# A change to a kernel

A Trainium2 kernel in raw Bass. Each change is traced through the code before it is run; then its result is given, and at the end why.

## The inputs

From the reference program:

~~~python
kernel_name = 'mk_hybrid_d1_jaxref_r8_55ced4'
~~~

The reference program's inputs, by name, type and shape:

~~~text
L0_attn_a_x: float32 [8, 256, 256]
L0_attn_a_nu_log: float32 [32]
L0_attn_a_theta_log: float32 [32]
L0_attn_a_B_re: float32 [32, 256]
L0_attn_a_B_im: float32 [32, 256]
L0_attn_a_C_re: float32 [256, 32]
L0_attn_a_C_im: float32 [256, 32]
L0_attn_a_D: float32 [256]
L0_attn_b_Wq: float32 [256, 256]
L0_attn_b_bq: float32 [256]
L0_attn_b_Wk: float32 [256, 256]
L0_attn_b_bk: float32 [256]
L0_attn_b_Wv: float32 [256, 256]
L0_attn_b_bv: float32 [256]
L0_attn_b_Wo: float32 [256, 256]
L0_attn_b_bo: float32 [256]
L0_ffn_W_up: float32 [1024, 256]
L0_ffn_W_gate: float32 [1024, 256]
L0_ffn_W_down: float32 [256, 1024]
~~~

## The kernel

This version passes the check below. Parts that the changes do not touch are left out, as marked.

~~~python
import concourse.bass as bass
from concourse import mybir
from contextlib import ExitStack
def hybrid_block_kernel(nc, x, nu, theta, b_maps, c_maps, dvec,
                        wq, bq, wk, bk, wv, bv, wo, bo, w_up, w_gate, w_down, out):
    F32, F16, BF16, I32 = mybir.dt.float32, mybir.dt.float16, mybir.dt.bfloat16, mybir.dt.int32
    ALU, ACT, AX = mybir.AluOpType, mybir.ActivationFunctionType, mybir.AxisListType
    P = 128
    B, T, D = x.shape
    TT = T // P
    KD = D // P
    FE = w_up.shape[1]
    NE = FE // P
    H = 16
    HD = D // H
    HT = P // HD
    NST = c_maps.shape[0] // 4
    HG = 4
    NG = H // HG
    SLOT = HG * T + HG * P
    CR = 6 * HD
    LN_EPS, Q_EPS = 1e-5, 1e-8
    UP = 2.0 ** 11
    KHID = 0.25 / (UP * UP)
    NEG = -1.0e30
    ROUND = 12582912.0
    ROUND16 = 192.0
    TWO_PI = 6.283185
    BF16_ONES = 1.0 + 0x3F80 * 2.0 ** -23
    Q_PART = (0, 1, 2, 0, 0, 1)
    K_PART = (0, 1, 0, 1, 2, 0)
    NORM_SCALE = (1.0, UP, 1.0, UP)
    ctx = ExitStack()
    with ctx:
        def sb(name, shape, dt):
            return ctx.enter_context(nc.sbuf_tensor(name, shape, dt))
        def sem(name):
            return ctx.enter_context(nc.semaphore(name))
# ... lines 39 to 80 left out
        x2b = sb("x2b", [P, TT, D], F32)
        x3 = sb("x3", [P, TT, D], F32)
        x4 = sb("x4", [P, TT, D], F32)
        xd = sb("xd", [P, TT, D], F32)
# ... lines 85 to 92 left out
        rec = sb("rec", [P, 4, T], F32)
# ... lines 94 to 104 left out
        v_s = sb("v_s", [P, TT, H, 2 * HD], F32)
# ... lines 106 to 121 left out
        ffn_ps = [ctx.enter_context(nc.psum_tensor(f"ffn_ps{n}", [P, 2, T], F32)) for n in range(3)]
        att_ps = ctx.enter_context(nc.psum_tensor("att_ps", [P, 3, 512], F32))
        att_side = ctx.enter_context(nc.psum_tensor("att_side", [P, 512], F32))
        ffn_side = ctx.enter_context(nc.psum_tensor("ffn_side", [P, 512], F32))
# ... lines 126 to 174 left out
        s_v = sem("v_done")
# ... lines 176 to 188 left out
        s_msk = sem("masked")
# ... lines 190 to 193 left out
        s_on = sem("heads_normalised")
        s_oT = sem("attention_ready")
        s_xbo = sem("bias_added")
        s_wo = sem("wo_done")
# ... lines 198 to 204 left out
        def head(g, slot):
            return g // 2 * (H // 2) + 2 * slot + g % 2
        N2 = 2 * NG
        ST = 16 * (len(Q_PART) + len(K_PART))
# ... lines 209 to 221 left out
        def settled(eng):
            eng.nop(nofuse=True)
# ... lines 224 to 264 left out
            def store(q):
                sp.wait_ge(s_res[1], q + 1)
                sp.dma_start(o_v[q], x4[:, :, :]).then_inc(s_out, 16)
            def first_trip():
                load_x(2)
                sp.wait_ge(s_ones, 1)
                sp.wait_ge(s_quant[1], NE // 2)
                sp.dma_start(k_st[1][CR:CR + 3], k_even[CR:CR + 3]).then_inc(s_odd, 16)
                first_stacks()
# ... lines 274 to 277 left out
            def trip(b, odd, load=True):
                if load:
                    load_x(b + 3)
                max_rows(b, odd)
                sp.wait_ge(s_lt, b * N2)
                settled(sp)
                stacks(b + 1, 1 - odd)
                store(b - 1)
                sp.wait_ge(s_out, b * 16)
                settled(sp)
            def last_trip(b, odd):
                max_rows(b, odd)
                store(b - 1)
                sp.wait_ge(s_out, b * 16)
# ... lines 292 to 305 left out
        def _(pool):
            g = nc.gpsimd
            n = [0]
            def link(ins):
                n[0] += 1
                ins.then_inc(s_pprep, 1)
                pool.wait_ge(s_pprep, n[0])
            g.iota(steps_i[:, :], pattern=[[1, T]], base=0, channel_multiplier=0)
            g.memset(expo[:, 0:1], -0.5)
# ... lines 315 to 319 left out
            def norm_rstd(n_, q):
                pool.wait_ge(s_mv[n_], q + 1)
                settled(pool)
                g.tensor_scalar(vs[:, n_], mv[:, n_, :, 1], LN_EPS, NORM_SCALE[n_] ** -2,
                                ALU.add, ALU.mult).then_inc(s_vs[n_], 1)
                pool.wait_ge(s_vs[n_], q + 1)
                g.tensor_tensor(rstd[:, n_], vs[:, n_], expo[:, 0:1].to_broadcast([P, TT]),
                                ALU.pow).then_inc(s_rstd[n_], 1)
            def skip_scale(q):
                for t in range(TT):
                    pool.wait_ge(s_h[0], q * TT + t + 1)
                    g.tensor_tensor(xd[:, t], h[0][:, t], d_b[:, :], ALU.mult).then_inc(s_dh, 1)
            def skip_add(q):
                for t in range(TT):
                    pool.wait_ge(s_dh, q * TT + t + 1)
                    g.tensor_tensor(xd[:, t], xd[:, t], xin[:, t], ALU.add).then_inc(s_xd, 1)
            def skip(q, apart=False):
                skip_scale(q)
                if apart:
                    pool.wait_ge(s_rec, q * 2 + 2)
                skip_add(q)
            def hidden_low(f, q, u):
                pool.wait_ge(s_hhi[f], q * (NE // 2) + u + 1)
                g.tensor_tensor(hid_lo[:, 2 * u:2 * u + 2], hid[:, u % 2], hid_hi[:, 2 * u:2 * u + 2],
                                ALU.subtract).then_inc(s_hlo[f], 1)
            def add_bias(q, first):
                pool.wait_ge(s_res[0], q + 1)
                if not first:
                    pool.wait_ge(s_x3, q)
                for t in range(TT):
                    ins = g.tensor_tensor(x2b[:, t], x2[:, t], bo_b[:, :], ALU.add)
                ins.then_inc(s_xbo, 1)
            def mask(q, k):
                v = pexp[:, k % 2]
                for m, blocks in enumerate((v[:, 0:HG * T].rearrange("p (h q) -> p h q", h=HG)[:, :, 0:P],
                                            v[:, HG * T:SLOT].rearrange("p (h q) -> p h q", h=HG))):
                    pool.wait_ge(s_exp, q * N2 + 2 * k + m + 1)
                    settled(pool)
                    g.affine_select(out=blocks, in_=blocks, compare_op=ALU.is_ge, fill=0.0, base=0,
                                    pattern=[[0, HG], [1, P]], channel_multiplier=-1).then_inc(s_msk, 1)
            g.memset(ones[:, :], 1.0)
            g.memset(ident_b[:, :], 0.0)
            link(g.memset(causal[:, :], 0.0))
            g.affine_select(out=ident_b[:, :], in_=ident_b[:, :], compare_op=ALU.not_equal, fill=1.0, base=0,
                            pattern=[[-1, P]], channel_multiplier=1)
            g.affine_select(out=causal[:, :], in_=causal[:, :], compare_op=ALU.is_ge, fill=NEG, base=0,
                            pattern=[[-1, P]], channel_multiplier=1).then_inc(s_const, 1)
            g.memset(v_s[:, :, :, :], 1.0).then_inc(s_const, 1)
            pool.wait_ge(s_omg, 1)
            g.tensor_tensor(col[:, 5:6], col[:, 4:5], expo[:, 1:2], ALU.pow).then_inc(s_gam, 1)
            norm_rstd(0, 0)
            pool.wait_ge(s_maps, 16 * len(maps))
            skip(0, apart=True)
            norm_rstd(1, 0)
            def first_trip():
                hidden_low(0, 0, 0)
                norm_rstd(0, 1)
                for u in range(1, NE // 2):
                    hidden_low(0, 0, u)
                skip_scale(1)
                pool.wait_ge(s_rec, 3)
                skip_add(1)
                norm_rstd(2, 0)
                norm_rstd(1, 1)
                pool.wait_ge(s_first, 8)
                add_bias(0, first=True)
                hidden_low(0, 1, 0)
                norm_rstd(0, 2)
                skip_scale(2)
            def second_trip():
                for u in range(1, NE // 2):
                    hidden_low(0, 1, u)
                pool.wait_ge(s_rec, 6)
                skip_add(2)
                norm_rstd(2, 1)
                norm_rstd(1, 2)
                mask(0, 0)
                mask(0, 1)
                norm_rstd(0, 3)
                mask(0, 2)
                mask(0, 3)
                skip(3)
                hidden_low(0, 2, 0)
            def trip(b, rec=True, load=True):
                norm_rstd(3, b - 1)
                hidden_low(0, b + 1, 1)
                add_bias(b, first=False)
                hidden_low(0, b + 1, 2)
                hidden_low(0, b + 1, 3)
                norm_rstd(2, b + 1)
                if rec:
                    norm_rstd(1, b + 2)
                hidden_low(1, b - 1, 0)
                mask(b, 0)
                hidden_low(1, b - 1, 1)
                mask(b, 1)
                mask(b, 2)
                mask(b, 3)
                if load:
                    norm_rstd(0, b + 3)
                hidden_low(1, b - 1, 2)
                hidden_low(1, b - 1, 3)
                if load:
                    skip(b + 3)
                if rec:
                    hidden_low(0, b + 2, 0)
            def last_trip(b):
                norm_rstd(3, b - 1)
                add_bias(b, first=False)
                hidden_low(1, b - 1, 0)
                mask(b, 0)
                mask(b, 1)
                hidden_low(1, b - 1, 1)
                mask(b, 2)
                mask(b, 3)
                hidden_low(1, b - 1, 2)
                hidden_low(1, b - 1, 3)
            first_trip()
            second_trip()
            with nc.gpsimd.Fori(1, B - 3) as b:
                trip(b)
            trip(B - 3, load=False)
            trip(B - 2, load=False, rec=False)
            last_trip(B - 1)
            norm_rstd(3, B - 1)
            for u in range(NE // 2 - 1):
                hidden_low(1, B - 1, u)
        @block.scalar
        def _(act):
            a = nc.scalar
            def copy_hT(n, q, src=None):
                act.wait_ge(s_tr[n], q + 1)
                dst = hT[n] if n in hT else hT_hi[n]
                src = side[n] if src is None else src
                a.copy(dst[:, :, :], src[:, :].rearrange("p (k t) -> p k t", k=KD)).then_inc(s_hi[n], 1)
            def tanh(f, q, u):
                act.wait_ge(s_ug[f], q * NE + 2 * u + 1)
                if u >= 2:
                    act.wait_ge(s_up1[f], q * (NE // 2) + u - 1)
                a.activation(th[:, u % 2], ffn_ps[2 * u % 3][:, :], ACT.Tanh,
                             scale=k_tanh[:, 0:1]).then_inc(s_th[f], 1)
            def high(f, q, u):
                act.wait_ge(s_hid[f], q * (NE // 2) + u + 1)
                a.copy(hid_hi[:, 2 * u:2 * u + 2], hid[:, u % 2]).then_inc(s_hhi[f], 1)
            def swiglu(f, q, us):
                for u in us:
                    tanh(f, q, u)
                    if u:
                        high(f, q, u - 1)
            def biased(q, m):
                act.wait_ge(s_qk, q * 2 + m + 1)
                for t in range(KD):
                    ins = a.activation(qk[:, m * KD + t], att_ps[:, m, t * T:(t + 1) * T], ACT.Identity,
                                       bias=(bq4, bk_c)[m][:, t:t + 1], scale=(HD ** -0.5, 1.0)[m])
                ins.then_inc(s_qkb, 1)
            def max_turned(q):
                act.wait_ge(s_mt, q + 1)
                a.copy(nmax_t[:, :], att_side[0:3 * H, 0:P].bitcast(BF16)).then_inc(s_ms, 1)
            def exp(q, k):
                if k >= 2:
                    act.wait_ge(s_pv, q * NG + k - 1)
                for m, (c0, c1, src) in enumerate((
                        (0, HG * T, att_ps[:, 0:2, :].rearrange("p a b -> p (a b)")),
                        (HG * T, SLOT, att_ps[:, 2, :]))):
                    act.wait_ge(s_lt, q * N2 + 2 * k + m + 1)
                    a.activation(pexp[:, k % 2, c0:c1], src, ACT.Exp).then_inc(s_exp, 1)
            def copy_heads(q):
                act.wait_ge(s_pv, q * NG + 2)
                a.copy(uT[:, :], att_side[:, :]).then_inc(s_uc, 1)
            act.wait_ge(s_nu, 32)
            a.activation(col[:, 0:1], nu_c[:, :], ACT.Exp)
            a.activation(col[:, 1:2], th_c[:, :], ACT.Exp).then_inc(s_theta, 1)
            act.wait_ge(s_mag, 1)
            a.activation(col[:, 3:4], col[:, 2:3], ACT.Exp).then_inc(s_theta, 1)
            act.wait_ge(s_theta, 2)
            a.activation(col[:, 14:15], col[:, 3:4], ACT.Sin)
            copy_hT(0, 0)
            act.wait_ge(s_phase, 1)
            a.activation(sin_t[:, :], turn[:, 0], ACT.Sin, scale=TWO_PI)
            act.wait_ge(s_phase, 2)
            a.activation(cos_t[:, :], turn[:, 1], ACT.Sin, scale=TWO_PI).then_inc(s_sin, 1)
            def magnitudes(m):
                act.wait_ge(s_wf[m], 16)
                a.activation(absw[m], w_f[m][:, :], ACT.Abs, accum_out=wsum[:, m:m + 1]).then_inc(s_abs, 1)
            def sign(m, u):
                c = FE // 2
                a.activation(signs[m][:, u * c:(u + 1) * c], w_f[m][:, u * c:(u + 1) * c],
                             ACT.Sign).then_inc(s_sgn[m], 1)
            magnitudes(0)
            a.activation(signs[0], w_f[0][:, :], ACT.Sign).then_inc(s_sgn[0], 1)
            magnitudes(1)
            a.activation(signs[1], w_f[1][:, :], ACT.Sign).then_inc(s_sgn[1], 1)
            magnitudes(2)
            copy_hT(1, 0)
            act.wait_ge(s_tab, 1)
            a.activation(col[:, 13:14], k_tanh[:, 0:1], ACT.Tanh)
            sign(2, 0)
            sign(2, 1)
            def first_trip():
                tanh(0, 0, 0)
                sign(2, 2)
                sign(2, 3)
                tanh(0, 0, 1)
                high(0, 0, 0)
                tanh(0, 0, 2)
                high(0, 0, 1)
                tanh(0, 0, 3)
                high(0, 0, 2)
                copy_hT(0, 1)
                high(0, 0, 3)
                act.wait_ge(s_w, 16 * len(att_weights))
                a.activation(bq4[:, :], bq_c[:, :], ACT.Copy, scale=HD ** -0.5).then_inc(s_bq, 1)
                act.wait_ge(s_bq, 1)
                copy_hT(2, 0)
                biased(0, 0)
                biased(0, 1)
                copy_hT(1, 1)
                tanh(0, 1, 0)
                tanh(0, 1, 1)
                high(0, 1, 0)
# ... lines 540 to 559 left out
            def trip(b, rec=True):
                if rec:
                    copy_hT(0, b + 2)
                tanh(0, b + 1, 2)
                high(0, b + 1, 1)
                tanh(0, b + 1, 3)
                copy_hT(3, b - 1)
                high(0, b + 1, 2)
                high(0, b + 1, 3)
                act.wait_ge(s_dn[0], b + 2)
                tanh(1, b - 1, 0)
                copy_hT(2, b + 1)
                tanh(1, b - 1, 1)
                max_turned(b)
                biased(b + 1, 0)
                high(1, b - 1, 0)
                biased(b + 1, 1)
                if rec:
                    copy_hT(1, b + 2)
                exp(b, 0)
                tanh(1, b - 1, 2)
                high(1, b - 1, 1)
                exp(b, 1)
                tanh(1, b - 1, 3)
                exp(b, 2)
                high(1, b - 1, 2)
                copy_heads(b)
                exp(b, 3)
                high(1, b - 1, 3)
                if rec:
                    tanh(0, b + 2, 0)
                    tanh(0, b + 2, 1)
                    act.wait_ge(s_dn[1], b)
                    high(0, b + 2, 0)
            def last_trip(b):
                copy_hT(3, b - 1)
                max_turned(b)
                tanh(1, b - 1, 0)
                tanh(1, b - 1, 1)
                exp(b, 0)
                exp(b, 1)
                tanh(1, b - 1, 2)
                exp(b, 2)
                exp(b, 3)
                tanh(1, b - 1, 3)
# ... lines 605 to 614 left out
        def _(dve):
# ... lines 616 to 621 left out
            def moments(m, q, src):
                for t in range(TT):
                    ins = v.bn_stats(stats[:, m, t], src[:, t])
                ins.then_inc(s_st0[m], 1)
                dve.wait_ge(s_st0[m], q + 1)
                settled(dve)
                for t in range(TT):
                    ins = v.bn_aggr(mv[:, m, t], stats[:, m, t])
                ins.then_inc(s_mv[m], 1)
            def normalise(m, q, src):
                dve.wait_ge(s_rstd[m], q + 1)
                for t in range(TT):
                    v.tensor_scalar(h[m][:, t], src[:, t], mv[:, m, t, 0:1], rstd[:, m, t:t + 1],
                                          ALU.subtract, ALU.mult).then_inc(s_h[m], 1)
            def low(m, q, src=None):
                dve.wait_ge(s_hi[m], q + 1)
                src = side[m] if src is None else src
                v.tensor_tensor(hT_lo[m][:, :, :], src[:, :].rearrange("p (k t) -> p k t", k=KD),
                                hT_hi[m][:, :, :], ALU.subtract).then_inc(s_lo[m], 1)
            def states(q):
                dve.wait_ge(s_bu, q + 1)
                lo, hi = slice(0, 2 * NST), slice(2 * NST, P)
                v.scalar_tensor_tensor(rec[lo, 0], att_side[lo, 0:T], col[lo, 5:6], cos_t[lo, :], ALU.mult, ALU.mult)
                v.scalar_tensor_tensor(rec[lo, 1], att_side[hi, 0:T], col[lo, 12:13], sin_t[lo, :], ALU.mult,
                                       ALU.mult).then_inc(s_rot, 1)
                dve.wait_ge(s_rot, q * 2 + 1)
                v.tensor_tensor(rec[lo, 2], rec[lo, 0], rec[lo, 1], ALU.add).then_inc(s_rot, 1)
                dve.wait_ge(s_rot, q * 2 + 2)
                v.tensor_tensor_scan(rec[lo, 3], decay[lo, :], rec[lo, 2], 0.0, ALU.mult, ALU.add).then_inc(s_rec, 1)
# ... lines 651 to 655 left out
            def recurrence(q):
                states(q)
                rotate_back(q)
# ... lines 659 to 664 left out
            def hidden(f, q, ks):
                for k in ks:
                    u = k // 2
                    if k % 2 == 0:
                        dve.wait_ge(s_th[f], q * (NE // 2) + u + 1)
                        if u >= 2:
                            dve.wait_ge(s_hlo[f], q * (NE // 2) + u - 1)
                        v.scalar_tensor_tensor(up1[:, u % 2], th[:, u % 2], 1.0, ffn_ps[k % 3][:, :],
                                               ALU.add, ALU.mult).then_inc(s_up1[f], 1)
                    else:
                        dve.wait_ge(s_ug[f], q * NE + k + 1)
                        dve.wait_ge(s_up1[f], q * (NE // 2) + u + 1)
                        v.scalar_tensor_tensor(hid[:, u % 2], up1[:, u % 2], KHID, ffn_ps[k % 3][:, :],
                                               ALU.mult, ALU.mult).then_inc(s_hid[f], 1)
            def ffn_residual(f, q, src, dst):
                dve.wait_ge(s_dn[f], q + 1)
                v.scalar_tensor_tensor(dst[:, :, :].rearrange("p t d -> p (t d)"), ffn_side[:, :], k_down[:, 1:2],
                                       src[:, :, :].rearrange("p t d -> p (t d)"),
                                       ALU.mult, ALU.add).then_inc(s_res[f], 1)
            def take_v(q):
                dve.wait_ge(s_v, q + 1)
                for t in range(TT):
                    ins = v.tensor_tensor(v_s[:, t, :, 0:HD],
                                          att_ps[:, 2, t * D:(t + 1) * D].rearrange("p (h d) -> p h d", h=H),
                                          bv_b[:, :].rearrange("p (h d) -> p h d", h=H), ALU.add)
                ins.then_inc(s_vr, 1)
# ... lines 691 to 700 left out
            def part0(q):
                dve.wait_ge(s_qkb, q * 2 + 2)
                v.tensor_copy(parts[:, 0], qk[:, :, :]).then_inc(s_p0, 1)
            def part1(q):
                dve.wait_ge(s_r1, q)
                v.tensor_copy(parts[:, 1], qk_r[:, :, :]).then_inc(s_p1, 1)
            def rest1(q):
                dve.wait_ge(s_p0, q)
                v.tensor_tensor(qk_r[:, :, :], qk[:, :, :], parts[:, 0], ALU.subtract).then_inc(s_r1, 1)
            def part2(q):
                dve.wait_ge(s_p1, q)
                v.tensor_tensor(parts[:, 2], qk_r[:, :, :], parts[:, 1], ALU.subtract).then_inc(s_p2, 1)
            def row_max(q, g):
                hs = slice(head(g, 0), head(g, HG - 1) + 1, 2)
                dve.wait_ge(s_s, q * N2 + 2 * g + 1)
                v.tensor_reduce(nmax[:, 1, hs], att_ps[:, 0:2, :].rearrange("p a (h k) -> p (a h) k", k=T), AX.X,
                                ALU.max, negate=True).then_inc(s_max, 1)
                dve.wait_ge(s_s, q * N2 + 2 * g + 2)
                v.tensor_reduce(nmax[:, 0, hs], att_ps[:, 2, :].rearrange("p (h k) -> p h k", k=P), AX.X,
                                ALU.max, negate=True).then_inc(s_max, 1)
# ... lines 721 to 729 left out
            def normalise_heads(q, half):
                if half == 0:
                    dve.wait_ge(s_uc, q + 1)
                    src = uT
                else:
                    dve.wait_ge(s_pv, q * NG + NG)
                    src = att_side
                v.transpose(heads_t[:, half], src[:, :]).then_inc(s_ut, 1)
                dve.wait_ge(s_ut, q * 2 + half + 1)
                u = heads_t[:, half].rearrange("p (g b e) -> p g b e", g=2, e=2 * HD)
                v.reciprocal(rsum[:, half], u[:, :, :, HD]).then_inc(s_rs, 1)
                dve.wait_ge(s_rs, q * 2 + half + 1)
                v.tensor_tensor(o[:, half].rearrange("p (b g d) -> p g b d", g=2, d=HD), u[:, :, :, 0:HD],
                                rsum[:, half].unsqueeze(3).to_broadcast([P, 2, T // 32, HD]), ALU.mult).then_inc(s_on, 1)
                dve.wait_ge(s_on, q * 2 + half + 1)
                v.transpose(oT[:, half], o[:, half]).then_inc(s_oT, 1)
            def turn_last(q, i, half, gs, src):
                dve.wait_ge(s_pv, q * NG + 2 + i)
                cols = slice(gs.start * T, gs.stop * T)
                v.transpose(heads_t[:, half, cols], src).then_inc(s_ut, 1)
                dve.wait_ge(s_ut, q * 2 + i + 1)
                u = heads_t[:, half].rearrange("p (g b e) -> p g b e", g=2, e=2 * HD)[:, gs]
                v.reciprocal(rsum[:, half, gs], u[:, :, :, HD]).then_inc(s_rs, 1)
                dve.wait_ge(s_rs, q * 2 + i + 1)
                v.tensor_tensor(o[:, half].rearrange("p (b g d) -> p g b d", g=2, d=HD)[:, gs], u[:, :, :, 0:HD],
                                rsum[:, half, gs].unsqueeze(3).to_broadcast([P, gs.stop - gs.start, T // 32, HD]),
                                ALU.mult).then_inc(s_on, 1)
            def turn_back_last(q, i, half):
                dve.wait_ge(s_on, q * 2 + i + 1)
                v.transpose(oT[:, half], o[:, half]).then_inc(s_oT, 1)
            def high_here(q, u):
                dve.wait_ge(s_hid[1], q * (NE // 2) + u + 1)
                v.tensor_copy(hid_hi[:, 2 * u:2 * u + 2], hid[:, u % 2]).then_inc(s_hhi[1], 1)
            def residual3(q, dst):
                dve.wait_ge(s_wo, q + 1)
                dve.wait_ge(s_xbo, q + 1)
                v.tensor_tensor(dst[:, :, :].rearrange("p t d -> p (t d)"), att_side[:, :],
                                x2b[:, :, :].rearrange("p t d -> p (t d)"), ALU.add).then_inc(s_x3, 1)
                dve.wait_ge(s_x3, q + 1)
# ... lines 769 to 786 left out
            link(v.tensor_scalar(turn[:, 0], steps[:, :], col[:, 9:10], None, ALU.mult))
            normalise(0, 0, xin)
            link(v.tensor_scalar(turn[:, 1], turn[:, 0], ROUND, ROUND, ALU.add, ALU.subtract))
            link(v.tensor_tensor(turn[:, 2], turn[:, 0], turn[:, 1], ALU.subtract))
# ... lines 791 to 808 left out
            def quantise(m, us):
                for u in us:
                    dve.wait_ge(s_sgn[m], u + 1 if m == 2 else 1)
                    if m == 2:
                        out, at = wd_q[:, 2 * u:2 * u + 2], slice(2 * u, 2 * u + 2)
                        mag, sgn_w = (t.rearrange("p (k e) -> p k e", e=D)[:, at] for t in (absw[m], signs[m]))
                    else:
                        at = slice(2 * P * u, 2 * P * (u + 1))
                        out = (wu_q, wg_q)[m][:, :, at]
                        mag, sgn_w = (t.rearrange("p (k e) -> p k e", e=FE)[:, :, at] for t in (absw[m], signs[m]))
                    v.scalar_tensor_tensor(out, mag, whalf[:, m:m + 1], sgn_w, ALU.is_gt,
                                           ALU.mult).then_inc(s_quant[m], 1)
            recurrence(0)
            threshold(0)
            v.tensor_scalar(k_tanh[:, :], wscale[:, 0:1], 0.5 / UP, None, ALU.mult).then_inc(s_tab, 1)
            quantise(0, (0,))
            residual1(0)
            moments(1, 0, x1)
            quantise(0, (1, 2))
            normalise(1, 0, x1)
            quantise(0, (3,))
            threshold(1)
            quantise(1, (0,))
            low(1, 0)
            quantise(1, (1, 2, 3))
            dve.wait_ge(s_tot, 3)
            link(v.tensor_scalar(wscale[:, 2:3], att_ps[:, 2, 0:1], 1.0 / (D * FE), Q_EPS, ALU.mult, ALU.add))
            link(v.tensor_scalar(whalf[:, 2:3], wscale[:, 2:3], 0.5, None, ALU.mult))
            def first_trip():
                hidden(0, 0, (0, 1))
                dve.wait_ge(s_x, 32)
                moments(0, 1, xin)
                hidden(0, 0, (2, 3, 4, 5))
                normalise(0, 1, xin)
                hidden(0, 0, (6, 7))
                quantise(2, range(NE // 2))
                states(1)
                link(v.tensor_scalar(k_down[:, 0:1], wscale[:, 0:1], wscale[:, 1:2], 2.0, ALU.mult, ALU.mult))
                link(v.tensor_scalar(k_down[:, 1:2], k_down[:, 0:1], wscale[:, 2:3], None, ALU.mult))
                ffn_residual(0, 0, x1, x2)
                dve.wait_ge(s_res[0], 1)
                moments(2, 0, x2)
                rotate_back(1)
                normalise(2, 0, x2)
                residual1(1)
                moments(1, 1, x1)
                normalise(1, 1, x1)
                first_parts(0)
                low(1, 1)
                first_parts(1)
                hidden(0, 1, (0, 1))
                take_v(0)
                dve.wait_ge(s_x, 48)
                moments(0, 2, xin)
                hidden(0, 1, (2, 3))
                normalise(0, 2, xin)
            def second_trip():
                hidden(0, 1, (4, 5, 6, 7))
                recurrence(2)
                row_max(0, 0)
                dve.wait_ge(s_xbo, 1)
                ffn_residual(0, 1, x1, x2)
                dve.wait_ge(s_res[0], 2)
                moments(2, 1, x2)
                row_max(0, 1)
                normalise(2, 1, x2)
                row_max(0, 2)
                residual1(2)
                row_max(0, 3)
                max_parts(0)
                moments(1, 2, x1)
                dve.wait_ge(s_x, 64)
                moments(0, 3, xin)
                normalise(1, 2, x1)
                low(1, 2)
                part0(1)
                rest1(1)
                hidden(0, 2, (0,))
                part1(1)
                part2(1)
                hidden(0, 2, (1,))
                normalise(0, 3, xin)
                normalise_heads(0, 0)
                hidden(0, 2, (2,))
                normalise_heads(0, 1)
                take_v(1)
                hidden(0, 2, (3,))
                residual3(0, x3)
            def trip(b, rec=True, load=True):
                moments(3, b - 1, x3)
                row_max(b, 0)
                normalise(3, b - 1, x3)
                hidden(0, b + 1, (4,))
                row_max(b, 1)
                hidden(0, b + 1, (5,))
                low(3, b - 1)
                hidden(0, b + 1, (6, 7))
                row_max(b, 2)
                if rec:
                    states(b + 2)
                dve.wait_ge(s_xbo, b + 1)
                ffn_residual(0, b + 1, x1, x2)
                dve.wait_ge(s_res[0], b + 2)
                moments(2, b + 1, x2)
                if rec:
                    rotate_back(b + 2)
                normalise(2, b + 1, x2)
                row_max(b, 3)
                max_parts(b)
                if rec:
                    residual1(b + 2)
                    moments(1, b + 2, x1)
                hidden(1, b - 1, (0, 1))
                if rec:
                    normalise(1, b + 2, x1)
                hidden(1, b - 1, (2, 3))
                part0(b + 1)
                if rec:
                    low(1, b + 2)
                hidden(1, b - 1, (4,))
                rest1(b + 1)
                hidden(1, b - 1, (5,))
                part1(b + 1)
                hidden(1, b - 1, (6, 7))
                part2(b + 1)
                if load:
                    dve.wait_ge(s_x, b * 16 + 64)
                    moments(0, b + 3, xin)
                normalise_heads(b, 0)
                normalise_heads(b, 1)
                if rec:
                    dve.wait_ge(s_hlo[1], b * (NE // 2) - 1)
                    hidden(0, b + 2, (0,))
                take_v(b + 1)
                if load:
                    normalise(0, b + 3, xin)
                if rec:
                    hidden(0, b + 2, (1,))
                    dve.wait_ge(s_hlo[1], b * (NE // 2))
                    hidden(0, b + 2, (2,))
                ffn_residual(1, b - 1, x3, x4)
                dve.wait_ge(s_res[1], b)
                if not rec:
                    row_max(b + 1, 0)
                residual3(b, x3)
                if rec:
                    hidden(0, b + 2, (3,))
            def last_trip(b):
                row_max(b, 1)
                moments(3, b - 1, x3)
                row_max(b, 2)
                normalise(3, b - 1, x3)
                row_max(b, 3)
                max_parts(b)
                low(3, b - 1)
                hidden(1, b - 1, (0, 1))
                high_here(b - 1, 0)
                hidden(1, b - 1, (2, 3))
                high_here(b - 1, 1)
                hidden(1, b - 1, (4, 5))
                high_here(b - 1, 2)
                turn_last(b, 0, 0, slice(0, 2), att_side[:, :])
                turn_back_last(b, 0, 0)
                turn_last(b, 1, 1, slice(0, 1), ffn_side[:, 0:T])
                hidden(1, b - 1, (6,))
                turn_last(b, 2, 1, slice(1, 2), att_side[:, 0:T])
                turn_back_last(b, 2, 1)
                hidden(1, b - 1, (7,))
                high_here(b - 1, 3)
                dve.wait_ge(s_xbo, b + 1)
                for t in range(TT):
                    dve.wait_ge(s_wo_half, t + 1)
                    v.tensor_tensor(x1[:, t], last_wo[t], x2b[:, t], ALU.add).then_inc(s_last, 1)
                    dve.wait_ge(s_last, 2 * t + 1)
                    v.bn_stats(stats[:, 3, t], x1[:, t]).then_inc(s_last, 1)
                dve.wait_ge(s_last, 2 * TT)
                settled(dve)
                for t in range(TT):
                    ins = v.bn_aggr(mv[:, 3, t], stats[:, 3, t])
                ins.then_inc(s_mv[3], 1)
                normalise(3, b, x1)
            first_trip()
            second_trip()
            with nc.vector.Fori(1, B - 3) as b:
                trip(b)
            trip(B - 3, load=False)
            trip(B - 2, load=False, rec=False)
            last_trip(B - 1)
            low(3, B - 1, att_side)
            ffn_residual(1, B - 2, x3, x4)
            hidden(1, B - 1, range(NE))
            dve.wait_ge(s_hhi[1], B * (NE // 2))
            v.tensor_tensor(hid_lo[:, NE - 2:NE], hid[:, 1], hid_hi[:, NE - 2:NE], ALU.subtract).then_inc(s_last_lo, 1)
            dve.wait_ge(s_out, (B - 1) * 16)
            for t, src in enumerate(last_down):
                dve.wait_ge(s_dn_half, t + 1)
                v.scalar_tensor_tensor(x4[:, t], src, k_down[:, 1:2], x1[:, t], ALU.mult,
                                       ALU.add).then_inc(s_res_half, 1)
        @block.tensor
        def _(pe):
            t_ = nc.tensor
            def transpose_norm(m, q, out=None):
                out = side[m] if out is None else out
                for t in range(TT):
                    pe.wait_ge(s_h[m], q * TT + t + 1)
                    for c in range(KD):
                        ins = t_.transpose(out[:, c * T + t * P:c * T + (t + 1) * P],
                                           h[m][:, t, c * P:(c + 1) * P], ident[:, :])
                ins.then_inc(s_tr[m], 1)
            def input_maps(q):
                pe.wait_ge(s_hi[0], q + 1)
                for c in range(KD):
                    both = bu_w[:, c].rearrange("p m n -> p (m n)")[:, 2 * NST:6 * NST]
                    ins = t_.matmul(att_side[:, 0:T], both, hT[0][:, c], start=(c == 0), stop=(c == KD - 1))
                ins.then_inc(s_bu, 1)
            def output_map(q):
                pe.wait_ge(s_rec, q * 2 + 2)
                for t in range(TT):
                    ins = t_.matmul(att_side[:, t * D:(t + 1) * D], rec_o[:, t * P:(t + 1) * P], c_w[:, :],
                                    start=True, stop=True)
                ins.then_inc(s_y, 1)
            def up_gate(f, q, ks, fresh=False):
                m = 2 * f + 1
                if ks[0] == 0:
                    pe.wait_ge(s_hi[m], q + 1)
                    pe.wait_ge(s_lo[m], q + 1)
                for k in ks:
                    u, j = k // 2, k % 2
                    if fresh:
                        pe.wait_ge(s_quant[j], u + 1)
                    if k >= 3 and j:
                        pe.wait_ge(s_up1[f], q * (NE // 2) + u)
                    elif k >= 3:
                        pe.wait_ge(s_hid[f], q * (NE // 2) + u - 1)
                    for e in (2 * u, 2 * u + 1):
                        for c in range(KD):
                            for part, src in enumerate((hT_hi[m], hT_lo[m])):
                                ins = t_.matmul(ffn_ps[k % 3][:, e % 2], (wu_q, wg_q)[j][:, c, e * P:(e + 1) * P],
                                                src[:, c], start=(c == 0 and part == 0),
                                                stop=(c == KD - 1 and part == 1))
                    ins.then_inc(s_ug[f], 1)
            def down(f, q, t, fresh=False):
                for e in range(NE):
                    if fresh:
                        pe.wait_ge(s_quant[2], e // 2 + 1)
                    if t == 0 and e in (0, NE - 2):
                        pe.wait_ge(s_hlo[f], q * (NE // 2) + NE // 2 - (e == 0))
                    for part, src in enumerate((hid_hi, hid_lo)):
                        ins = t_.matmul(ffn_side[:, t * D:(t + 1) * D], src[:, e, t * P:(t + 1) * P], wd_q[:, e],
                                        start=(e == 0 and part == 0), stop=(e == NE - 1 and part == 1))
                if t == TT - 1:
                    ins.then_inc(s_dn[f], 1)
            def project(q, m):
# ... lines 1062 to 1067 left out
            def project_v(q):
                for t in range(TT):
                    for c in range(KD):
                        ins = t_.matmul(att_ps[:, 2, t * D:(t + 1) * D], hT[2][:, c, t * P:(t + 1) * P],
                                        wv_s[:, c], start=(c == 0), stop=(c == KD - 1))
                ins.then_inc(s_v, 1)
            def scores(q, g, odd):
                if g == 0:
                    pe.wait_ge(s_st, q * ST + ST)
                    pe.wait_ge(s_vr, q + 1)
                else:
                    pe.wait_ge(s_max, q * N2 + 2 * g - 1)
                m2 = causal[:, :].unsqueeze(1).to_broadcast([P, 2, P])
                for j in range(HG // 2):
                    t_.matmul(att_ps[:, j, :].rearrange("p (h k) -> p h k", h=2)[:, :, P:T], ident_b[:, :], m2,
                              start=True, stop=False, skip_group_check=True)
                    for hh in range(2):
                        hd = head(g, 2 * j + hh)
                        ins = t_.matmul(att_ps[:, j, hh * T:(hh + 1) * T], q_st[odd][0:CR, hd, P:T], k_st[odd][0:CR, hd],
                                        start=False, stop=(hh == 1), skip_group_check=True)
                ins.then_inc(s_s, 1)
                if g:
                    pe.wait_ge(s_max, q * N2 + 2 * g)
                m4 = causal[:, :].unsqueeze(1).to_broadcast([P, HG, P])
                t_.matmul(att_ps[:, 2, :].rearrange("p (h k) -> p h k", h=HG), ident_b[:, :], m4,
                          start=True, stop=False, skip_group_check=True)
                for hh in range(HG):
                    hd = head(g, hh)
                    ins = t_.matmul(att_ps[:, 2, hh * P:(hh + 1) * P], q_st[odd][0:CR, hd, 0:P],
                                    k_st[odd][0:CR, hd, 0:P],
                                    start=False, stop=(hh == HG - 1), skip_group_check=True)
                ins.then_inc(s_s, 1)
# ... lines 1100 to 1106 left out
            def logits_t(q, g, odd):
                if g == 0:
                    pe.wait_ge(s_mr, q * 48 + 48)
                    pe.wait_ge(s_max, q * N2 + N2)
                else:
                    pe.wait_ge(s_exp, q * N2 + 2 * g - 1)
                for hh in range(HG):
# ... lines 1114 to 1123 left out
                ins.then_inc(s_lt, 1)
            def weigh_v(q, g, last=False):
                pe.wait_ge(s_msk, q * N2 + 2 * g + 1)
                bank, c0 = att_side, (g % 2) * T
                if last and g >= 2:
                    bank, c0 = (ffn_side, att_side)[g - 2], 0
                    if g == 3:
                        pe.wait_ge(s_ut, q * 2 + 1)
                elif g == 2:
                    pe.wait_ge(s_uc, q + 1)
                for hh in range(HG):
                    t_.matmul(bank[32 * hh:32 * hh + 32, c0:c0 + T], v_s[:, 0, head(g, hh)],
                              pexp[:, g % 2, hh * T:(hh + 1) * T], start=True, stop=False, skip_group_check=True)
                pe.wait_ge(s_msk, q * N2 + 2 * g + 2)
                for hh in range(HG):
                    ins = t_.matmul(bank[32 * hh:32 * hh + 32, c0 + P:c0 + T], v_s[:, 1, head(g, hh)],
                                    pexp[:, g % 2, HG * T + hh * P:HG * T + (hh + 1) * P],
                                    start=False, stop=True, skip_group_check=True)
                ins.then_inc(s_pv, 1)
            def project_out(q):
                pe.wait_ge(s_oT, q * 2 + 2)
                for t in range(TT):
                    for c in range(KD):
                        ins = t_.matmul(att_side[:, t * D:(t + 1) * D], oT[:, c, t * P:(t + 1) * P], wo_s[:, c],
                                        start=(c == 0), stop=(c == KD - 1))
                ins.then_inc(s_wo, 1)
            def stay_busy(n, bank=None):
                for _ in range(n):
                    out = att_ps[:, 2, :] if bank is None else bank[:, :, :].rearrange("p a t -> p (a t)")
                    t_.matmul(out.rearrange("p (h k) -> p h k", h=HG), ident_b[:, :],
                              ident_b[:, :].unsqueeze(1).to_broadcast([P, HG, P]), start=True, stop=True)
# ... lines 1155 to 1160 left out
            def total(m):
                pe.wait_ge(s_abs, m + 1)
                t_.matmul(att_ps[:, m, 0:1], ones[:, :], wsum[:, m:m + 1], start=True, stop=True).then_inc(s_tot, 1)
# ... lines 1164 to 1172 left out
            def first_trip():
                up_gate(0, 0, range(NE), fresh=True)
                transpose_norm(0, 1)
                stay_busy(3)
                input_maps(1)
                down(0, 0, 0, fresh=True)
                down(0, 0, 1)
                stay_busy(11)
                output_map(1)
                transpose_norm(2, 0)
                stay_busy(3)
                pe.wait_ge(s_w, 16 * len(att_weights))
                pe.wait_ge(s_const, 3)
                project(0, 0)
                project(0, 1)
                transpose_norm(1, 1)
                project_v(0)
                up_gate(0, 1, (0, 1, 2, 3))
            def second_trip():
                up_gate(0, 1, (4, 5))
                transpose_norm(0, 2)
                up_gate(0, 1, (6,))
                input_maps(2)
                up_gate(0, 1, (7,))
                down(0, 1, 0)
                scores(0, 0, 0)
                down(0, 1, 1)
                scores(0, 1, 0)
                output_map(2)
                scores(0, 2, 0)
                transpose_norm(2, 1)
                scores(0, 3, 0)
                pe.wait_ge(s_max, N2 - 1)
                project(1, 0)
                pe.wait_ge(s_x1, 3)
                turn_max(0)
                transpose_norm(1, 2)
                project(1, 1)
                up_gate(0, 2, (0,))
                pe.wait_ge(s_qkb, 4)
                logits_t(0, 0, 0)
                up_gate(0, 2, (1,))
                logits_t(0, 1, 0)
                weigh_v(0, 0)
                logits_t(0, 2, 0)
                up_gate(0, 2, (2,))
                weigh_v(0, 1)
                logits_t(0, 3, 0)
                weigh_v(0, 2)
                up_gate(0, 2, (3,))
                weigh_v(0, 3)
                pe.wait_ge(s_exp, N2)
                project_v(1)
                project_out(0)
            def trip(b, odd, rec=True):
                pe.wait_ge(s_x3, b)
                if rec:
                    transpose_norm(0, b + 2)
                scores(b, 0, odd)
                up_gate(0, b + 1, (4, 5))
                scores(b, 1, odd)
                up_gate(0, b + 1, (6,))
                transpose_norm(3, b - 1)
                up_gate(0, b + 1, (7,))
                if rec:
                    input_maps(b + 2)
                scores(b, 2, odd)
                pe.wait_ge(s_up1[0], b * (NE // 2) + 2 * (NE // 2))
                up_gate(1, b - 1, (0,))
                down(0, b + 1, 0)
                down(0, b + 1, 1)
                scores(b, 3, odd)
                up_gate(1, b - 1, (1, 2))
                if rec:
                    output_map(b + 2)
                transpose_norm(2, b + 1)
                pe.wait_ge(s_max, b * N2 + N2 - 1)
                project(b + 1, 0)
                if rec:
                    pe.wait_ge(s_x1, b + 3)
                turn_max(b)
                project(b + 1, 1)
                up_gate(1, b - 1, (3, 4))
                if rec:
                    pe.wait_ge(s_hi[2], b + 2)
                    transpose_norm(1, b + 2)
                pe.wait_ge(s_qkb, b * 2 + 4)
                logits_t(b, 0, odd)
                up_gate(1, b - 1, (5,))
                logits_t(b, 1, odd)
                up_gate(1, b - 1, (6,))
                weigh_v(b, 0)
                logits_t(b, 2, odd)
                up_gate(1, b - 1, (7,))
                weigh_v(b, 1)
                logits_t(b, 3, odd)
                if rec:
                    pe.wait_ge(s_up1[1], b * (NE // 2))
                    up_gate(0, b + 2, (0,))
                weigh_v(b, 2)
                pe.wait_ge(s_exp, b * N2 + N2)
                project_v(b + 1)
                weigh_v(b, 3)
                if rec:
                    pe.wait_ge(s_hid[1], b * (NE // 2))
                    up_gate(0, b + 2, (1,))
                down(1, b - 1, 0)
                if rec:
                    up_gate(0, b + 2, (2,))
                down(1, b - 1, 1)
                if not rec:
                    scores(b + 1, 0, 1 - odd)
                project_out(b)
                if rec:
                    up_gate(0, b + 2, (3,))
            def last_trip(b, odd):
                scores(b, 1, odd)
                scores(b, 2, odd)
                scores(b, 3, odd)
                transpose_norm(3, b - 1)
                pe.wait_ge(s_hid[1], (b - 1) * (NE // 2))
                stay_busy(8, ffn_ps[2])
                pe.wait_ge(s_x3, b)
                turn_max(b)
                up_gate(1, b - 1, (0, 1, 2, 3))
                logits_t(b, 0, odd)
                up_gate(1, b - 1, (4,))
                logits_t(b, 1, odd)
                weigh_v(b, 0, last=True)
                logits_t(b, 2, odd)
                up_gate(1, b - 1, (5,))
                weigh_v(b, 1, last=True)
                logits_t(b, 3, odd)
                weigh_v(b, 2, last=True)
                up_gate(1, b - 1, (6,))
                weigh_v(b, 3, last=True)
                up_gate(1, b - 1, (7,))
                pe.wait_ge(s_oT, b * 2 + 2)
                for t in range(TT):
                    for c in range(KD):
                        ins = t_.matmul(last_wo[t], oT[:, c, t * P:(t + 1) * P], wo_s[:, c],
                                        start=(c == 0), stop=(c == KD - 1))
                    ins.then_inc(s_wo_half, 1)
                down(1, b - 1, 0)
            first_trip()
            pe.wait_ge(s_ones, 1)
            second_trip()
            pe.wait_ge(s_odd, 16)
            with nc.tensor.Fori(1, B - 4, 2) as b:
                trip(b, 1)
                trip(b + 1, 0)
            trip(B - 3, 1)
            trip(B - 2, 0, rec=False)
            last_trip(B - 1, 1)
            transpose_norm(3, B - 1, att_side)
            down(1, B - 2, 1)
            up_gate(1, B - 1, range(NE))
            pe.wait_ge(s_res[1], B - 1)
            for e0, e1 in ((0, 4), (4, 6), (6, NE)):
                if e1 == NE:
                    pe.wait_ge(s_last_lo, 1)
                else:
                    pe.wait_ge(s_hlo[1], (B - 1) * (NE // 2) + e1 // 2)
                for t, dst in enumerate(last_down):
                    for e in range(e0, e1):
                        for part, src in enumerate((hid_hi, hid_lo)):
                            ins = t_.matmul(dst, src[:, e, t * P:(t + 1) * P], wd_q[:, e],
                                            start=(e == 0 and part == 0), stop=(e == NE - 1 and part == 1))
                    if e1 == NE:
                        ins.then_inc(s_dn_half, 1)
def kernel(**inputs):
    import numpy as np
    import concourse.bacc as bacc
    from concourse.bass_utils import run_bass_kernel_spmd
    a = {k.replace("L0_attn_a_", "a_").replace("L0_attn_b_", "b_").replace("L0_ffn_", "f_"): np.asarray(v)
         for k, v in inputs.items()}
    heads = lambda w: w.reshape(8, 2, 16, 256).transpose(3, 1, 2, 0).reshape(256, 256)
    bias = lambda b: b.reshape(8, 2, 16).transpose(2, 0, 1).reshape(128, 2)
    b_re, b_im, c_re, c_im = (a[k].T for k in ("a_B_re", "a_B_im", "a_C_re", "a_C_im"))
    laid = {
        "x": a["a_x"],
        "nu": np.tile(a["a_nu_log"], 4).reshape(128, 1), "theta": np.tile(a["a_theta_log"], 4).reshape(128, 1),
        "b_maps": np.stack([np.concatenate([b_re, b_im] * 2, 1), np.concatenate([b_im, b_re] * 2, 1)], 1),
        "c_maps": np.concatenate([c_re, c_im, c_im, c_re], 0),
        "d": a["a_D"],
        "wq": heads(a["b_Wq"]), "bq": bias(a["b_bq"]), "wk": heads(a["b_Wk"]), "bk": bias(a["b_bk"]),
        "wv": a["b_Wv"].T, "bv": a["b_bv"], "wo": a["b_Wo"].T, "bo": a["b_bo"],
        "w_up": a["f_W_up"].T, "w_gate": a["f_W_gate"].T, "w_down": a["f_W_down"].T,
    }
    nc = bacc.Bacc("TRN2", target_bir_lowering=False, num_devices=1)
    arrays, args = {}, []
    for name, v in laid.items():
        v = np.ascontiguousarray(v)
        arrays[f"in_{name}"] = v
        args.append(nc.dram_tensor(f"in_{name}", v.shape, mybir.dt.from_np(v.dtype), kind="ExternalInput").ap())
    args.append(nc.dram_tensor("out_0", a["a_x"].shape, mybir.dt.float32, kind="ExternalOutput").ap())
    hybrid_block_kernel(nc, *args)
    r = run_bass_kernel_spmd(nc, [arrays], core_ids=[0])
    return r.results[0]["out_0"]
~~~

## The check

Each version is built for the chip and then run in the instruction-level simulator with its race detector on. The run must end, and the outputs must be finite and agree with the reference within bounds. A version can fail by a data race, a semaphore race, a deadlock, NaN or inf, wrong values, a read of memory that it has not written, or a refusal by the build. The simulator fills memory that was never written with NaN and refuses most reads of bytes that still belong to an earlier tile.

## Change 1, to the kernel above

~~~diff
--- before.py
+++ after.py
@@ -432,6 +432,7 @@
                 hidden_low(1, b - 1, 1)
                 mask(b, 2)
                 mask(b, 3)
+                pool.wait_ge(s_oT, b * 2 + 2)
                 hidden_low(1, b - 1, 2)
                 hidden_low(1, b - 1, 3)
             first_trip()
@@ -897,12 +898,19 @@
             def trip(b, rec=True, load=True):
                 moments(3, b - 1, x3)
                 row_max(b, 0)
-                normalise(3, b - 1, x3)
-                hidden(0, b + 1, (4,))
-                row_max(b, 1)
-                hidden(0, b + 1, (5,))
-                low(3, b - 1)
-                hidden(0, b + 1, (6, 7))
+                if rec:
+                    normalise(3, b - 1, x3)
+                    hidden(0, b + 1, (4,))
+                    row_max(b, 1)
+                    hidden(0, b + 1, (5,))
+                    low(3, b - 1)
+                    hidden(0, b + 1, (6, 7))
+                else:
+                    hidden(0, b + 1, (4, 5))
+                    normalise(3, b - 1, x3)
+                    row_max(b, 1)
+                    hidden(0, b + 1, (6, 7))
+                    low(3, b - 1)
                 row_max(b, 2)
                 if rec:
                     states(b + 2)
@@ -925,12 +933,19 @@
                 part0(b + 1)
                 if rec:
                     low(1, b + 2)
-                hidden(1, b - 1, (4,))
-                rest1(b + 1)
-                hidden(1, b - 1, (5,))
-                part1(b + 1)
-                hidden(1, b - 1, (6, 7))
-                part2(b + 1)
+                    hidden(1, b - 1, (4,))
+                    rest1(b + 1)
+                    hidden(1, b - 1, (5,))
+                    part1(b + 1)
+                    hidden(1, b - 1, (6, 7))
+                    part2(b + 1)
+                else:
+                    rest1(b + 1)
+                    hidden(1, b - 1, (4,))
+                    part1(b + 1)
+                    hidden(1, b - 1, (5,))
+                    part2(b + 1)
+                    hidden(1, b - 1, (6, 7))
                 if load:
                     dve.wait_ge(s_x, b * 16 + 64)
                     moments(0, b + 3, xin)
@@ -946,15 +961,16 @@
                     hidden(0, b + 2, (1,))
                     dve.wait_ge(s_hlo[1], b * (NE // 2))
                     hidden(0, b + 2, (2,))
+                if not rec:
+                    row_max(b + 1, 0)
                 ffn_residual(1, b - 1, x3, x4)
                 dve.wait_ge(s_res[1], b)
                 if not rec:
-                    row_max(b + 1, 0)
+                    row_max(b + 1, 1)
                 residual3(b, x3)
                 if rec:
                     hidden(0, b + 2, (3,))
             def last_trip(b):
-                row_max(b, 1)
                 moments(3, b - 1, x3)
                 row_max(b, 2)
                 normalise(3, b - 1, x3)
@@ -970,10 +986,9 @@
                 turn_last(b, 0, 0, slice(0, 2), att_side[:, :])
                 turn_back_last(b, 0, 0)
                 turn_last(b, 1, 1, slice(0, 1), ffn_side[:, 0:T])
-                hidden(1, b - 1, (6,))
                 turn_last(b, 2, 1, slice(1, 2), att_side[:, 0:T])
                 turn_back_last(b, 2, 1)
-                hidden(1, b - 1, (7,))
+                hidden(1, b - 1, (6, 7))
                 high_here(b - 1, 3)
                 dve.wait_ge(s_xbo, b + 1)
                 for t in range(TT):
@@ -1270,23 +1285,27 @@
                     pe.wait_ge(s_up1[1], b * (NE // 2))
                     up_gate(0, b + 2, (0,))
                 weigh_v(b, 2)
+                if not rec:
+                    weigh_v(b, 3)
                 pe.wait_ge(s_exp, b * N2 + N2)
                 project_v(b + 1)
-                weigh_v(b, 3)
+                if rec:
+                    weigh_v(b, 3)
                 if rec:
                     pe.wait_ge(s_hid[1], b * (NE // 2))
                     up_gate(0, b + 2, (1,))
                 down(1, b - 1, 0)
                 if rec:
                     up_gate(0, b + 2, (2,))
+                else:
+                    scores(b + 1, 0, 1 - odd)
                 down(1, b - 1, 1)
                 if not rec:
-                    scores(b + 1, 0, 1 - odd)
+                    scores(b + 1, 1, 1 - odd)
                 project_out(b)
                 if rec:
                     up_gate(0, b + 2, (3,))
             def last_trip(b, odd):
-                scores(b, 1, odd)
                 scores(b, 2, odd)
                 scores(b, 3, odd)
                 transpose_norm(3, b - 1)
~~~

### Trace

1. The hunks in order:
 - Pool `last_trip`: adds `pool.wait_ge(s_oT, b * 2 + 2)` before `hidden_low(1, b - 1, 2)`.
 - DVE `trip`, rec=False: `hidden(0, b+1, (4, 5))` now precedes `normalise(3, b-1)`, and `low(3, b-1)` follows `hidden (6, 7)`. Touches `ffn_ps`, `side[3]`, `hT_lo[3]`.
 - DVE `trip`, rec=False: `rest1/part1/part2` each move ahead of a `hidden(1, ...)`. Touches `qk_r`, `parts`, `hid`.
 - DVE tail of `trip`: `row_max(b+1, 0)` goes before `ffn_residual(1, b-1)`; `row_max(b+1, 1)` goes before `residual3` and leaves `last_trip`. Touches `nmax`, `att_ps`, `s_max`.
 - DVE `last_trip`: `hidden (6)` moves behind the last turn.
 - PE `trip`, rec=False: `weigh_v(b, 3)` goes before `project_v`; `scores(b+1, 0)` between the two `down`s; `scores(b+1, 1)` before `project_out`, and out of `last_trip`.
 The rec=True order is unchanged, so only b=B-2 and b=B-1 matter.

2. Can the new Pool wait hang? With b=B-1 it needs s_oT = 2B. `normalise_heads` adds two per block for B-1 blocks, and two `turn_back_last` add the rest. They need `weigh_v(b, 0..3)`, hence masks 0 to 3, all before the wait on Pool. On DVE, what precedes the last `turn_back_last` is `hidden(1, b-1, (4, 5))`: k=4 waits s_hlo[1] >= 4(b-1)+1, from `hidden_low` 0, also before the wait. `high_here` 2 needs only s_hid. `hidden (6, 7)` now follows `turn_back_last`, and k=6 wants 4(b-1)+2, from `hidden_low` 1, before the wait too. No cycle through Pool.

3. Does PE still reach `weigh_v(b, 3, last=True)` with hidden 6 later? Before it stands `up_gate(1, b-1, (6,))`, with u=3, j=0: s_hid[1] >= 4(b-1)+2, from k=1 and k=3. After it, `up_gate (7,)` wants s_up1[1] >= 4(b-1)+3, from k=4. Neither needs k=6. `weigh_v` 3 also wants s_ut >= 2b+1, which the first `turn_last` gives. ACT's `exp(b, 3)` precedes `tanh(1, b-1, 3)`, so mask 3 does not depend on hidden 6 either. `turn_last(b, 2, ...)` then gets s_pv = 4b+4.

4. Do the later Pool subtractions leave `hid` exposed? `hidden_low` 2 reads `hid[:, 0]`, and the next writer of that half is `hidden(1, B-1)` k=1. DVE reaches it only after `ffn_residual(1, B-2)`, which waits s_dn[1] >= B-1. `down` there waits s_hlo[1] at 4(B-2)+3 and +4. The subtraction is therefore complete. In the same block k=7 writes `hid[:, 1]` after k=6 waited for `hidden_low` 1. Lines of ACT after its last printed `tanh` are left out; nothing is assumed about them.

5. With `hidden(0, b+1, (4, 5))` first, q=B-1, is anything it needs behind `normalise(3)`? PE issues `scores(b, 0)`, `up_gate(0, b+1, (4, 5))`, `scores(b, 1)`, and `transpose_norm(3)` only after gate 6. Gate 4 wants s_hid >= 4q+1 and gate 5 wants s_up1 >= 4q+2, both from the preceding trip's k=0..3. ACT's `tanh(0, q, 2)` is before `copy_hT(3)`. k=4 wants s_hlo[0] >= 4q+1, and Pool did `hidden_low(0, b+2, 0)` in the earlier trip. Pool's `norm_rstd(3, b-1)` depends on `moments(3)`, which still stands first. So k=4 and k=5 proceed.

6. Then k=6 and k=7 before `low(3)`: gate 7 follows `transpose_norm(3)`, which waits s_h[3], and `normalise(3)` is ahead on DVE. k=6 wants s_hlo[0] >= 4q+2; Pool `hidden_low(0, b+1, 1)` needs ACT `high(0, b+1, 1)`, which ACT issues before `copy_hT(3)`. Could the bank behind `side[3]` be overwritten while `low` is late? Its location is left out, but PE writes before `up_gate(1, b-1, (0,))` go to `ffn_ps` (gate 7) and `att_ps` (`scores`), and that `up_gate` waits s_hi[3] and s_lo[3] before `down(0, b+1, 0)` touches `ffn_side`. If `side[3]` is a side bank, this holds it.

7. `rest1`, `part1`, `part2` wait only on s_p0, s_r1 and s_p1, all raised earlier on DVE, each on the producer that the next reads: the Trainium skill's page on VectorE says DRAIN does not make a same-engine read-after-write safe, and these waits do. Is a DMA still reading `parts` of block b? `scores(b, 0)` waits s_st for the whole of stack b, and `row_max(b, 0)` waits s_s from it, earlier on DVE. The overwrite is ordered. Body of `stacks` is left out.

8. `weigh_v(b, 3)` earlier, b=B-2: it waits s_msk 8b+7 and 8b+8. Pool's masks 2 and 3 follow one another; mask 3 needs `exp(b, 3)`, which needs s_pv >= 4b+2 (`weigh_v` 0, 1) and logits 3, already issued. ACT's `copy_heads` needs the same s_pv, and `high(1, b-1, 2)` needs hidden k=5, free by step 7. The target is `att_side` columns 256:512, and `weigh_v` 2 waited s_uc, so the copy has read them. `v_s` is rewritten by `take_v`, which waits s_v from `project_v`, now behind. On TensorE matmuls complete in program order by the Trainium skill's TensorE page.

9. `scores(b+1, 0)` between the downs writes `att_ps` 0, 1, 2. It waits s_st for B-1 and s_vr >= b+2, so `take_v` has read bank 2; exps of b were waited by s_exp >= 8b+8 before `project_v`. SP issues `stacks(b+1)` before `store(b-1)`, so s_st does not need `ffn_residual`. `ffn_side` columns of t=0 are already stopped, and the other bank's starts do not reach it: the Trainium skill's PSUM page limits `first_mm` to the output's bank.

10. Cycle at the tail? PE: down t=0, scores 0, down t=1, scores 1, project_out. DVE: take_v, row_max 0, ffn_residual, row_max 1, residual3. Row_max 0 needs s_s 8(b+1)+2; scores 1 needs s_max 8(b+1)+1 and +2; `ffn_residual` needs s_dn = b from down t=1, which has no DVE wait. Row_max 1 needs scores 1; residual3 needs s_wo. Each wait points backwards. Scores 1 first writes banks 0 and 1 while row_max 0 may read bank 2: different banks, and bank 2 waits the second s_max.

11. `last_trip` then starts with `scores(b, 2)`, waiting s_max 8b+3 and 8b+4, from row_max 1. Scores for groups 0 to 3 and row_max 0 to 3 each run once, so s_s and s_max still reach 8b+8. `nmax` columns of group 1 overwrite block b's only after `logits_t(b)` was issued on PE and `max_parts(b)` on DVE; the body of `max_parts` is left out. Parity: `1 - odd` is 1 in `trip(B-2, 0)`, matching `last_trip(B-1, 1)`.

12. Nothing found fails. The riskiest new access is `scores(b+1, 1)` over `att_ps` ahead of `project_out`; it closes on `pe.wait_ge(s_max, q * N2 + 2 * g - 1)` and its second half on `2 * g`, raised by the `row_max` placed before `ffn_residual`. Forecast: the run ends with the right values.

Verdict before the run: it passes the check (chance of passing: 91 in 100).

### Result

The version passed the check. It also gave the right result on a Trainium2 chip.

## Why change 1 passed

A near version failed with a data race:

~~~text
RaceCondition: Single-core race (core 0)
WRITE(v_s) without proper synchronization with prior op READ(v_s) which is PE instruction #2421, but this WRITE is only synchronized with PE instructions through #2420.
Prior Instruction I-4430 :  PE Matmult wait:S[masked]>=55 out=[dt.float32@att_side_set+256:[[512, 32], [1, 256]]] in=[dt.float32@pexp_set+1536:[[3072, 128], [1, 256]], dt.float32@v_s_set+288:[[1024, 128], [1, 32]]] start_tensor_calc=True stop_tensor_calc=False tile_size=(128, 32) tile_position=(0, 0) 
[cut]
~~~

From that version to this one:

~~~diff
--- before.py
+++ after.py
@@ -951,11 +951,9 @@
                     moments(0, b + 3, xin)
                 normalise_heads(b, 0)
-                if not rec:
-                    take_v(b + 1)
                 normalise_heads(b, 1)
                 if rec:
                     dve.wait_ge(s_hlo[1], b * (NE // 2) - 1)
                     hidden(0, b + 2, (0,))
-                    take_v(b + 1)
+                take_v(b + 1)
                 if load:
                     normalise(0, b + 3, xin)
@@ -1288,7 +1286,10 @@
                     up_gate(0, b + 2, (0,))
                 weigh_v(b, 2)
+                if not rec:
+                    weigh_v(b, 3)
                 pe.wait_ge(s_exp, b * N2 + N2)
                 project_v(b + 1)
-                weigh_v(b, 3)
+                if rec:
+                    weigh_v(b, 3)
                 if rec:
                     pe.wait_ge(s_hid[1], b * (NE // 2))
~~~

The place most easily broken is `v_s` in the trip with `rec=False`. `take_v(b + 1)` overwrites it and by itself waits only on `s_v`, the increment on the last matmul of `project_v`. `weigh_v(b, 3)` reads the old `v_s`.

This version orders the pair twice. PE issues `weigh_v(b, 3)` before `project_v(b + 1)`, and the TensorE page states that matmuls complete in program order, so `s_v` covers those reads. DVE also runs `normalise_heads(b, 1)` first, whose wait `dve.wait_ge(s_pv, q * NG + NG)` is met by `weigh_v(b, 3)`.

The near version lost both: PE had `project_v` first, and `take_v` stood between the two `normalise_heads`. The message names `READ(v_s)` by #2421 with `S[masked]>=55`: 6·8 + 2·3 + 1, group 3 of block 6. `v_s_set+288` is head 9, the first of that group, and `att_side_set+256` its half of the bank. The write is ordered only through #2420, likely the last matmul of `project_v`.

The kernel before the change had the same PE order and was protected by the `s_pv` wait. Either hunk alone should close the pair (not run). The rule comes from the message; the order comes from the code and the TensorE page.

The trace in hindsight. Step 8 decided it: "`v_s` is rewritten by `take_v`, which waits s_v from `project_v`, now behind", together with TensorE completing in program order. It does not mention the second protection, `normalise_heads(b, 1)` ahead of `take_v`. Step 12 ranks `scores(b+1, 1)` as riskiest, while the near run broke at `v_s`.



Step 6 rests on the unprinted place of `side[3]`, step 7 on the unprinted `stacks`, step 9 on unprinted SP calls, step 11 on `max_parts`. The pass settles those doubts for the simulator, and the chip run gave the right result.

To carry over. When a change reorders matmuls that read an SBUF tensor around the matmul whose semaphore releases its overwrite, check that every reader is issued before that increment, or that the writer's engine already knows the last reader complete in another way, as here by a wait on the last reader's own semaphore.
